# A change to a kernel

A Trainium2 kernel in Tile for eight cores. Each change is traced through the code before it is run; then its result is given, and at the end why.

## The inputs

From the reference program:

~~~python
kernel_name = 'mk_adaln_d1_jaxref_r8_cdbb3a'
~~~

The reference program's inputs, by name, type and shape, before any split over the cores:

~~~text
L0_attn_x: bfloat16 [4, 512, 256]
L0_attn_wq: bfloat16 [256, 256]
L0_attn_bq: bfloat16 [256]
L0_attn_wk: bfloat16 [256, 256]
L0_attn_bk: bfloat16 [256]
L0_attn_wv: bfloat16 [256, 256]
L0_attn_bv: bfloat16 [256]
L0_attn_wg: bfloat16 [256, 256]
L0_attn_bg: bfloat16 [256]
L0_attn_wo: bfloat16 [256, 256]
L0_attn_bo: bfloat16 [256]
L0_attn_gn_w: bfloat16 [256]
L0_attn_gn_b: bfloat16 [256]
L0_attn_gamma: bfloat16 [16]
L0_ffn_gate_kernel: bfloat16 [256, 8]
L0_ffn_w0_kernel: bfloat16 [8, 256, 512]
L0_ffn_w1_kernel: bfloat16 [8, 256, 512]
L0_ffn_wo_kernel: bfloat16 [8, 512, 256]
L0_c: bfloat16 [4, 256]
L0_wmod: bfloat16 [256, 1536]
~~~

## The kernel

This version passes the check below. Lines that stand in the diff are not repeated here, as marked.

~~~python
import concourse.bass as bass
import concourse.tile as tile
from concourse import mybir
from concourse.libnrt import (
    PhysicalAddress,
    get_dma_mask_from_physical,
    logical_to_physical_core_id,
)
F32 = mybir.dt.float32
BF = mybir.dt.bfloat16
I32 = mybir.dt.int32
U32 = mybir.dt.uint32
ALU = mybir.AluOpType
ACT = mybir.ActivationFunctionType
ENG = mybir.EngineType
EPS = 1e-5
def input_shard_spec():
    b = ("core_a", "core_b")
    spec = {"L0_attn_x": (b, None, None), "L0_c": (b, None)}
    for n in ("wq", "wk", "wv", "wg"):
        spec["L0_attn_" + n] = (None, "hbm")
    for n in ("bq", "bk", "bv", "bg", "gn_w", "gn_b", "gamma"):
        spec["L0_attn_" + n] = ("hbm",)
    return spec
def kernel(tc, ins, outs):
    nc = tc.nc
    A = {k.replace("L0_", "").replace("attn_", "").replace("ffn_", "f_"): v[:] for k, v in ins.items()}
    out = outs[0][:]
    pid = nc.partition_id()
    hh = pid % 2
    with (
        tc.sbuf_pool(name="cst", bufs=1) as cst,
        tc.sbuf_pool(name="wts", bufs=1) as wts,
# ... lines 34 to 222 stand in the diff
                    else:
# ... lines 224 to 233 stand in the diff
                    for i in range(4):
# ... lines 235 to 242 stand in the diff
                        nc.tensor.matmul(pr[:, cs], sb_[:, c - 1, :], qd[:, cs], start=True, stop=False)
# ... lines 244 to 276 stand in the diff
                pst = pp.tile([128, 2], F32, name="pst", tag="pp")
                nc.tensor.matmul(pst[:], bda[:], mv2[:], start=True, stop=True)
                gm = act.tile([128, 2], F32, name="gm")
                nc.vector.tensor_copy(gm[:], pst[:])
                ab = act.tile([128, 3], F32, name="ab")
# ... lines 282 to 287 stand in the diff
                nc.scalar.activation(rn[:, 0:256], pr[:, 0:256], ACT.Identity, bias=ab[:, 1:2], scale=ab[:, 0:1])
# ... lines 289 to 294 stand in the diff
                    pa = PhysicalAddress.from_phys(pp_, node_id=arm.node_id_4)
                    mask = get_dma_mask_from_physical(arm.pa.phys, pp_)
# ... lines 297 to 307 stand in the diff
                tc.manual_schedule(engines={ENG.PE}),
            ):
                st3 = act.tile([128, 2, 6], F32, name="st3")
                mv3 = act.tile([128, 2, 2], F32, name="mv3")
                rs3 = act.tile([128, 2], F32, name="rs3")
                xn2 = act.tile([128, 2, 256], BF, name="xn2")
                h2T = act.tile([128, 2, 256], BF, name="h2T")
                pt2 = pq2.tile([128, 2, 256], BF, name="pt2")
                for t in range(2):
                    nc.vector.bn_stats(st3[:, t, :], x1[:, t, :])
                    nc.vector.bn_aggr(mv3[:, t, :], st3[:, t, :])
                    nc.vector.tensor_scalar(rs3[:, t:t + 1], mv3[:, t, 1:2], EPS, None, ALU.add)
                    nc.gpsimd.tensor_tensor(rs3[:, t:t + 1], rs3[:, t:t + 1], mhalf[:, 0:1], ALU.pow)
                    nc.vector.tensor_scalar(xn2[:, t, :], x1[:, t, :], mv3[:, t, 0:1], rs3[:, t:t + 1], ALU.subtract, ALU.mult)
                    for k in range(2):
                        nc.tensor.transpose(pt2[:, k, t * 128:(t + 1) * 128], xn2[:, t, k * 128:(k + 1) * 128], ident[:])
                for k in range(2):
                    nc.scalar.activation(h2T[:, k, :], pt2[:, k, :], ACT.Identity, bias=modc[:, 4 + k:5 + k], scale=modc[:, 6 + k:7 + k])
                pl = pq2.tile([128, 2, 8], F32, name="pl")
                for t in range(2):
                    for k in range(2):
                        nc.tensor.matmul(pl[:, t, :], h2T[:, k, t * 128:(t + 1) * 128], gk[:, k, :], start=(k == 0), stop=(k == 1))
                lg = act.tile([128, 2, 8], F32, name="lg")
                nc.vector.tensor_copy(lg[:], pl[:])
                m8 = act.tile([128, 2, 8], F32, name="m8")
                i8 = act.tile([128, 2, 8], U32, name="i8")
                for t in range(2):
                    nc.vector.max(m8[:, t, :], lg[:, t, :])
                    nc.vector.max_index(i8[:, t, :], m8[:, t, :], lg[:, t, :])
                i8f = act.tile([128, 2, 2], F32, name="i8f")
                nc.vector.tensor_copy(i8f[:], i8[:, :, 0:2])
                dm = act.tile([128, 2], F32, name="dm")
                nc.vector.tensor_tensor(dm[:], m8[:, :, 0], m8[:, :, 1], ALU.subtract)
                th = act.tile([128, 2], F32, name="th")
                nc.scalar.activation(th[:], dm[:], ACT.Tanh, scale=0.5)
                w12 = act.tile([128, 2, 2], F32, name="w12")
                nc.vector.tensor_scalar(w12[:, :, 0], th[:], 0.5, 0.5, ALU.mult, ALU.add)
                nc.vector.tensor_scalar(w12[:, :, 1], th[:], -0.5, 0.5, ALU.mult, ALU.add)
                eq = act.tile([128, 2, 2, 8], F32, name="eq")
                for t in range(2):
                    nc.vector.tensor_tensor(eq[:, t], it8[:].unsqueeze(1).to_broadcast([128, 2, 8]),
                                            i8f[:, t, :].unsqueeze(2).to_broadcast([128, 2, 8]), ALU.is_equal)
                    nc.vector.tensor_tensor(eq[:, t], eq[:, t], w12[:, t, :].unsqueeze(2).to_broadcast([128, 2, 8]), ALU.mult)
                comb = act.tile([128, 2, 8], F32, name="comb")
                nc.vector.tensor_tensor(comb[:], eq[:, :, 0, :], eq[:, :, 1, :], ALU.add)
                acc = act.tile([128, 2, 256], F32, name="acc")
                for e in range(8):
                    inter = rot.tile([128, 4, 256], BF, name="inter")
                    for g in range(2):
                        p0 = pq1.tile([128, 2, 256], F32, name="p0")
                        p1 = pq1.tile([128, 2, 256], F32, name="p1")
                        for w, p in ((w0, p0), (w1, p1)):
                            for j in range(2):
                                m = (2 * g + j) * 128
                                for k in range(2):
                                    nc.tensor.matmul(p[:, j, :], w[:, e, k, m:m + 128], h2T[:, k, :], start=(k == 0), stop=(k == 1))
                        s0 = rot.tile([128, 2, 256], BF, name="s0")
                        nc.scalar.activation(s0[:], p0[:], ACT.Silu)
                        nc.vector.tensor_tensor(inter[:, 2 * g:2 * g + 2, :], p1[:], s0[:], ALU.mult)
                    py = pq2.tile([128, 2, 256], F32, name="py")
                    for t in range(2):
                        for m in range(4):
                            nc.tensor.matmul(py[:, t, :], inter[:, m, t * 128:(t + 1) * 128], w2[:, e, m, :], start=(m == 0), stop=(m == 3))
                        if e == 0:
                            nc.vector.tensor_scalar(acc[:, t, :], py[:, t, :], comb[:, t, e:e + 1], None, ALU.mult)
                        else:
                            nc.vector.scalar_tensor_tensor(acc[:, t, :], py[:, t, :], comb[:, t, e:e + 1], acc[:, t, :], ALU.mult, ALU.add)
                for t in range(2):
                    nc.vector.tensor_tensor(acc[:, t, :], acc[:, t, :], gab[:, 256:512], ALU.mult)
                    nc.vector.tensor_tensor(ob[:, t * 256:(t + 1) * 256], acc[:, t, :], x1[:, t, :], ALU.add)
            for arm in tc.SwitchCoreId([ENG.Pool]):
                me = arm.logical % 8
                root = arm.logical - me
                def m_of(r):
                    return get_dma_mask_from_physical(logical_to_physical_core_id(root + r, arm.node_id_4),
                                                      logical_to_physical_core_id(root, arm.node_id_4))
                pa = PhysicalAddress.from_phys(logical_to_physical_core_id(root, arm.node_id_4), node_id=arm.node_id_4)
                cc.remote_dma(F[:, me, :], ob[:], remote_sem=cc.sems[1], pid=pa.pnc, routing_id=pa.rid, dma_engine_mask=m_of(me))
                if me == 0:
                    cc.wait_inc(cc.sems[1], sum(bin(m_of(r)).count("1") for r in range(8)), acquire=[F[:]])
        ov = out.rearrange("b s d -> (b s) d").rearrange("(r t p) d -> p r t d", t=2, p=128)
        for r in range(4):
            (nc.sync if r % 2 else nc.scalar).dma_start(
                ov[:, 2 * r:2 * r + 2], F[:, 2 * r:2 * r + 2, :].rearrange("p r (t d) -> p r t d", t=2))
~~~

## The check

Each version is built for the chip and then run in the instruction-level simulator with its race detector on. The run must end, and the outputs must be finite and agree with the reference within bounds. A version can fail by a data race, a semaphore race, a deadlock, NaN or inf, wrong values, a read of memory that it has not written, or a refusal by the build. The simulator fills memory that was never written with NaN and refuses most reads of bytes that still belong to an earlier tile. Tile gives a tile its slot at its first write; tiles of one tag take their slots in the order in which the code first writes them, while other ready work may be reordered; a deadlock over slots is found when the kernel is built.

## Change 1, to the kernel above

~~~diff
--- before.py
+++ after.py
@@ -34,189 +34,200 @@
         tc.sbuf_pool(name="act", bufs=1) as act,
         tc.sbuf_pool(name="rot", bufs=2) as rot,
     ):
-        xb = act.tile([128, 4, 256], BF, name="xb")
-        xv = A["x"][0].rearrange("(t p) d -> p t d", p=128)
-        for h in range(2):
-            nc.sync.dma_start(xb[:, 2 * h:2 * h + 2, :], xv[:, 2 * h:2 * h + 2, :])
-        cT = cst.tile([128, 2], BF, name="cT")
-        nc.scalar.dma_start(cT[:], A["c"].rearrange("o (k p) -> p (o k)", p=128), allow_slow_non_contiguous=True)
-        wmod = wts.tile([128, 2, 1536], BF, name="wmod")
-        wmv = A["wmod"].rearrange("(k p) n -> p k n", p=128)
-        nc.scalar.dma_start(wmod[:, :, 0:512], wmv[:, :, 0:512])
-        wqT = wts.tile([128, 2, 128], BF, name="wqT")
-        wkv = wts.tile([128, 2, 256], BF, name="wkv")
-        wgT = wts.tile([128, 2, 128], BF, name="wgT")
         def wview(n):
             return A[n].rearrange("(k p) n -> p k n", p=128)
-        nc.sync.dma_start(wkv[:, :, 0:128], wview("wk"))
-        nc.sync.dma_start(wqT[:], wview("wq"))
-        nc.sync.dma_start(wkv[:, :, 128:256], wview("wv"))
-        nc.sync.dma_start(wgT[:], wview("wg"))
-        gcol = cst.tile([128, 1], BF, name="gcol")
-        growb = cst.tile([128, 8], BF, name="growb")
-        nc.gpsimd.dma_start(growb[:], A["gamma"].partition_broadcast(128))
-        gsrc = A["gamma"]
-        nc.gpsimd.dma_start(gcol[:], bass.AP(gsrc.tensor, gsrc.offset, [[1, 8], [0, 16], [1, 1]]),
-                            allow_slow_non_contiguous=True)
-        cols = cst.tile([128, 5], BF, name="cols")
-        for i, n in enumerate(("bq", "bk", "bg", "gn_w", "gn_b")):
-            nc.gpsimd.dma_start(cols[:, i:i + 1], A[n].rearrange("(p o) -> p o", o=1), allow_slow_non_contiguous=True)
-        brow = cst.tile([128, 256], BF, name="brow")
-        nc.vector.memset(brow[:], 0.0)
-        nc.gpsimd.dma_start(brow[0:1, 0:128], A["bk"].rearrange("(o n) -> o n", o=1))
-        nc.gpsimd.dma_start(brow[0:1, 128:256], A["bv"].rearrange("(o n) -> o n", o=1))
-        nc.sync.dma_start(wmod[:, :, 512:1536], wmv[:, :, 512:1536])
-        wo = wts.tile([128, 2, 256], BF, name="wo")
-        nc.sync.dma_start(wo[:, 0, :], A["wo"][bass.ds(hh * 128, 128), :])
-        nc.sync.dma_start(wo[:, 1, :], A["wo"][bass.ds(128 - hh * 128, 128), :])
-        xo = act.tile([128, 2, 256], BF, name="xo")
-        nc.sync.dma_start(xo[:], A["x"][0, bass.ds(hh * 256, 256), :].rearrange("(t p) d -> p t d", p=128))
-        bob = cst.tile([128, 256], BF, name="bob")
-        nc.gpsimd.dma_start(bob[:], A["bo"].partition_broadcast(128))
-        gk = wts.tile([128, 2, 8], BF, name="gk")
-        nc.gpsimd.dma_start(gk[:], A["f_gate_kernel"].rearrange("(k p) n -> p k n", p=128))
-        w0 = wts.tile([128, 8, 2, 512], BF, name="w0")
-        w1 = wts.tile([128, 8, 2, 512], BF, name="w1")
-        w2 = wts.tile([128, 8, 4, 256], BF, name="w2")
-        for e in range(8):
-            nc.sync.dma_start(w0[:, e], A["f_w0_kernel"][e].rearrange("(k p) n -> p k n", p=128))
-            nc.sync.dma_start(w1[:, e], A["f_w1_kernel"][e].rearrange("(k p) n -> p k n", p=128))
-            nc.sync.dma_start(w2[:, e], A["f_wo_kernel"][e].rearrange("(k p) n -> p k n", p=128))
-        ident = cst.tile([128, 128], BF, name="ident")
-        nc.vector.memset(ident[:], 1.0)
-        nc.gpsimd.affine_select(out=ident[:], in_=ident[:], pattern=[[1, 128]], compare_op=ALU.is_equal,
-                                fill=0.0, base=0, channel_multiplier=-1)
-        ones = cst.tile([128, 128], BF, name="ones")
-        nc.vector.memset(ones[:], 1.0)
-        bd = cst.tile([128, 128], BF, name="bd")
-        bda = cst.tile([128, 128], F32, name="bda")
-        for t, v in ((bd, 1.0), (bda, -1.0 / 16.0)):
-            tv = t[:].rearrange("p (a b) -> p a b", b=16)
-            nc.vector.memset(t[:], v)
-            nc.gpsimd.affine_select(out=tv, in_=tv, pattern=[[-16, 8], [0, 16]], compare_op=ALU.is_ge,
-                                    fill=0.0, base=0, channel_multiplier=1)
-            nc.gpsimd.affine_select(out=tv, in_=tv, pattern=[[16, 8], [0, 16]], compare_op=ALU.is_ge,
-                                    fill=0.0, base=15, channel_multiplier=-1)
-        mpar = cst.tile([128, 2], F32, name="mpar")
-        ipar = cst.tile([128, 2], I32, name="ipar")
-        nc.gpsimd.iota(ipar[:], pattern=[[0, 2]], base=0, channel_multiplier=1)
-        nc.vector.tensor_scalar(ipar[:], ipar[:], 4, 1, ALU.logical_shift_right, ALU.bitwise_and)
-        nc.vector.tensor_copy(mpar[:, 1:2], ipar[:, 0:1])
-        nc.vector.tensor_scalar(mpar[:, 0:1], mpar[:, 1:2], -1.0, 1.0, ALU.mult, ALU.add)
-        mhalf = cst.tile([128, 2], F32, name="mhalf")
-        nc.vector.memset(mhalf[:], -0.5)
-        it8 = cst.tile([128, 8], F32, name="it8")
-        nc.gpsimd.iota(it8[:], pattern=[[1, 8]], base=0, channel_multiplier=0, allow_small_or_imprecise_dtypes=True)
-        colf = cst.tile([128, 5], F32, name="colf")
-        nc.vector.tensor_copy(colf[:], cols[:])
-        gcf = cst.tile([128, 1], F32, name="gcf")
-        nc.vector.tensor_copy(gcf[:], gcol[:])
-        grf = cst.tile([128, 8], F32, name="grf")
-        nc.vector.tensor_copy(grf[:], growb[:])
-        D = cst.tile([128, 8, 128], BF, name="D")
-        gsc = cst.tile([128, 8, 128], F32, name="gsc")
-        nc.vector.tensor_copy(gsc[:], grf[:].unsqueeze(2).to_broadcast([128, 8, 128]))
-        nc.vector.memset(gsc[:, :, 0:1], 0.0)
-        idr = cst.tile([128, 8, 128], F32, name="idr")
-        nc.vector.memset(idr[:], 1.0)
-        nc.gpsimd.affine_select(out=idr[:], in_=idr[:], pattern=[[0, 8], [1, 128]], compare_op=ALU.is_equal,
-                                fill=0.0, base=0, channel_multiplier=-1)
-        nc.vector.tensor_tensor_scan(D[:].rearrange("p h n -> p (h n)"), gsc[:].rearrange("p h n -> p (h n)"),
-                                     idr[:].rearrange("p h n -> p (h n)"), 0.0, ALU.mult, ALU.add)
-        Dq = cst.tile([128, 128], F32, name="Dq")
-        zr = cst.tile([128, 128], F32, name="zr")
-        nc.vector.memset(zr[:], 0.0)
-        gcb = cst.tile([128, 128], F32, name="gcb")
-        nc.vector.tensor_copy(gcb[:], gcf[:].to_broadcast([128, 128]))
-        nc.vector.tensor_tensor_scan(Dq[:], gcb[:], zr[:], 1.0, ALU.mult, ALU.add)
-        dk8 = D[:, :, 127]
-        g128 = Dq[:, 127:128]
-        bqe = cst.tile([128, 2], F32, name="bqe")
-        nc.vector.tensor_scalar(bqe[:], mpar[:], colf[:, 0:1], None, ALU.mult)
-        vb = act.tile([128, 4, 8 * 128 + 128], BF, name="vb")
-        nc.gpsimd.memset(vb[:], 0.0)
-        F = act.tile([128, 8, 512], BF, name="F")
-        nc.gpsimd.memset(F[:], 0.0)
-        Gr = act.tile([128, 256], BF, name="Gr")
-        G = act.tile([128, 512], BF, name="G")
-        ob = act.tile([128, 512], BF, name="ob")
-        def vdiag(c):
-            base = vb[:, c, :]
-            return base[:, 0:8 * 144].rearrange("p (h x) -> p h x", x=144)[:, :, 0:16]
-        x1 = act.tile([128, 2, 256], F32, name="x1")
+        with tc.manual_schedule():
+            growb = cst.tile([128, 8], BF, name="growb")
+            nc.scalar.dma_start(growb[:], A["gamma"].partition_broadcast(128))
+            cT = cst.tile([128, 2], BF, name="cT")
+            nc.scalar.dma_start(cT[:], A["c"].rearrange("o (k p) -> p (o k)", p=128), allow_slow_non_contiguous=True)
+            wmod = wts.tile([128, 2, 1536], BF, name="wmod")
+            wmv = A["wmod"].rearrange("(k p) n -> p k n", p=128)
+            nc.scalar.dma_start(wmod[:, :, 0:512], wmv[:, :, 0:512])
+            xb = act.tile([128, 4, 256], BF, name="xb")
+            xv = A["x"][0].rearrange("(t p) d -> p t d", p=128)
+            for h in range(2):
+                nc.sync.dma_start(xb[:, 2 * h:2 * h + 2, :], xv[:, 2 * h:2 * h + 2, :])
+            wqT = wts.tile([128, 2, 128], BF, name="wqT")
+            wkv = wts.tile([128, 2, 256], BF, name="wkv")
+            wgT = wts.tile([128, 2, 128], BF, name="wgT")
+            nc.sync.dma_start(wkv[:, :, 0:128], wview("wk"))
+            nc.sync.dma_start(wqT[:], wview("wq"))
+            nc.sync.dma_start(wkv[:, :, 128:256], wview("wv"))
+            nc.sync.dma_start(wgT[:], wview("wg"))
+            brow = cst.tile([128, 256], BF, name="brow")
+            nc.vector.memset(brow[:].bitcast(U32), 0)
+            nc.sync.dma_start(brow[0:1, 0:128], A["bk"].rearrange("(o n) -> o n", o=1))
+            nc.sync.dma_start(brow[0:1, 128:256], A["bv"].rearrange("(o n) -> o n", o=1))
+            nc.sync.dma_start(wmod[:, :, 512:1536], wmv[:, :, 512:1536])
+            wo = wts.tile([128, 2, 256], BF, name="wo")
+            nc.sync.dma_start(wo[:, 0, :], A["wo"][bass.ds(hh * 128, 128), :])
+            nc.sync.dma_start(wo[:, 1, :], A["wo"][bass.ds(128 - hh * 128, 128), :])
+            xo = act.tile([128, 2, 256], BF, name="xo")
+            nc.sync.dma_start(xo[:], A["x"][0, bass.ds(hh * 256, 256), :].rearrange("(t p) d -> p t d", p=128))
+            w0 = wts.tile([128, 8, 2, 512], BF, name="w0")
+            w1 = wts.tile([128, 8, 2, 512], BF, name="w1")
+            w2 = wts.tile([128, 8, 4, 256], BF, name="w2")
+            bob = cst.tile([128, 256], BF, name="bob")
+            gk = wts.tile([128, 2, 8], BF, name="gk")
+            nc.vector.memset(bob[:].bitcast(U32), 0)
+            nc.sync.dma_start(bob[0:1, :], A["bo"].rearrange("(o n) -> o n", o=1))
+            nc.sync.dma_start(gk[:], A["f_gate_kernel"].rearrange("(k p) n -> p k n", p=128))
+            for e in range(8):
+                nc.sync.dma_start(w0[:, e], A["f_w0_kernel"][e].rearrange("(k p) n -> p k n", p=128))
+                nc.sync.dma_start(w1[:, e], A["f_w1_kernel"][e].rearrange("(k p) n -> p k n", p=128))
+                nc.sync.dma_start(w2[:, e], A["f_wo_kernel"][e].rearrange("(k p) n -> p k n", p=128))
+            idr = cst.tile([128, 8, 128], BF, name="idr")
+            nc.vector.memset(idr[:].rearrange("p h n -> p (h n)").bitcast(U32), 0x3F803F80)
+            ident = cst.tile([128, 128], BF, name="ident")
+            nc.vector.memset(ident[:], 1.0)
+            ones = cst.tile([128, 128], BF, name="ones")
+            nc.vector.memset(ones[:], 1.0)
+            nc.gpsimd.affine_select(out=idr[:], in_=idr[:], pattern=[[0, 8], [1, 128]], compare_op=ALU.is_equal,
+                                    fill=0.0, base=0, channel_multiplier=-1)
+            nc.gpsimd.affine_select(out=ident[:], in_=ident[:], pattern=[[1, 128]], compare_op=ALU.is_equal,
+                                    fill=0.0, base=0, channel_multiplier=-1)
+            ipar = cst.tile([128, 2], I32, name="ipar")
+            nc.gpsimd.iota(ipar[:], pattern=[[0, 2]], base=0, channel_multiplier=1)
+            cols = cst.tile([128, 6], BF, name="cols")
+            gsrc = A["gamma"]
+            for i, n in enumerate(("bq", "bk", "bg", "gn_w", "gn_b")):
+                nc.gpsimd.dma_start(cols[:, i:i + 1], A[n].rearrange("(p o) -> p o", o=1), allow_slow_non_contiguous=True)
+                if i == 1:
+                    nc.gpsimd.dma_start(cols[:, 5:6], bass.AP(gsrc.tensor, gsrc.offset, [[1, 8], [0, 16], [1, 1]]),
+                                        allow_slow_non_contiguous=True)
+            mhalf = cst.tile([128, 2], F32, name="mhalf")
+            nc.vector.memset(mhalf[:], -0.5)
+            it8 = cst.tile([128, 8], F32, name="it8")
+            nc.gpsimd.iota(it8[:], pattern=[[1, 8]], base=0, channel_multiplier=0, allow_small_or_imprecise_dtypes=True)
+            bd = cst.tile([128, 128], BF, name="bd")
+            nc.vector.memset(bd[:], 1.0)
+            bda = cst.tile([128, 128], F32, name="bda")
+            nc.vector.memset(bda[:], -1.0 / 16.0)
+            zr = cst.tile([128, 128], F32, name="zr")
+            nc.vector.memset(zr[:], 0.0)
+            vb = act.tile([128, 4, 8 * 128 + 128], BF, name="vb")
+            nc.vector.memset(vb[:, 0, :].bitcast(U32), 0)
+            Gr = act.tile([128, 256], BF, name="Gr")
+            G = act.tile([128, 512], BF, name="G")
+            ob = act.tile([128, 512], BF, name="ob")
+            F = act.tile([128, 8, 512], BF, name="F")
+            x1 = act.tile([128, 2, 256], F32, name="x1")
+            mpar = cst.tile([128, 2], F32, name="mpar")
+            nc.vector.tensor_scalar(ipar[:], ipar[:], 4, 1, ALU.logical_shift_right, ALU.bitwise_and)
+            nc.vector.tensor_copy(mpar[:, 1:2], ipar[:, 0:1])
+            nc.vector.tensor_scalar(mpar[:, 0:1], mpar[:, 1:2], -1.0, 1.0, ALU.mult, ALU.add)
+            D = cst.tile([128, 8, 128], BF, name="D")
+            gsc = cst.tile([128, 8, 128], BF, name="gsc")
+            sc = cst.tile([128, 2], BF, name="sc")
+            nc.scalar.activation(sc[:], cT[:], ACT.Silu)
+            def dscan(hs):
+                nc.vector.tensor_copy(gsc[:, hs, :], growb[:, hs].unsqueeze(2).to_broadcast([128, 4, 128]))
+                nc.vector.memset(gsc[:, hs, 0:1], 0.0)
+                nc.vector.tensor_tensor_scan(D[:, hs].rearrange("p h n -> p (h n)"), gsc[:, hs].rearrange("p h n -> p (h n)"),
+                                             idr[:, hs].rearrange("p h n -> p (h n)"), 0.0, ALU.mult, ALU.add)
+            dscan(slice(0, 4))
+            st = act.tile([128, 4, 6], F32, name="st")
+            mv = act.tile([128, 4, 2], F32, name="mv")
+            rs = act.tile([128, 4], F32, name="rs")
+            xn = act.tile([128, 4, 256], BF, name="xn")
+            for t in range(4):
+                nc.vector.bn_stats(st[:, t, :], xb[:, t, :])
+                nc.vector.bn_aggr(mv[:, t, :], st[:, t, :])
+                if t % 2:
+                    ts = slice(t - 1, t + 1)
+                    nc.vector.tensor_scalar(rs[:, ts], mv[:, ts, 1], EPS, None, ALU.add)
+                    nc.gpsimd.tensor_tensor(rs[:, ts], rs[:, ts], mhalf[:], ALU.pow)
+            scb = cst.tile([128, 2, 128], BF, name="scb")
+            nc.vector.tensor_copy(scb[:], sc[:].unsqueeze(2).to_broadcast([128, 2, 128]))
+            modc = cst.tile([128, 8], F32, name="modc")
+            def sel(t):
+                tv = t[:].rearrange("p (a b) -> p a b", b=16)
+                nc.gpsimd.affine_select(out=tv, in_=tv, pattern=[[-16, 8], [0, 16]], compare_op=ALU.is_ge,
+                                        fill=0.0, base=0, channel_multiplier=1)
+                nc.gpsimd.affine_select(out=tv, in_=tv, pattern=[[16, 8], [0, 16]], compare_op=ALU.is_ge,
+                                        fill=0.0, base=15, channel_multiplier=-1)
+            def vdiag(c):
+                return vb[:, c, 0:8 * 144].rearrange("p (h x) -> p h x", x=144)[:, :, 0:16]
+            dk8 = D[:, :, 127]
+            Dq = cst.tile([128, 128], F32, name="Dq")
+            g128 = Dq[:, 127:128]
+            colf = cst.tile([128, 6], F32, name="colf")
+            bqe = cst.tile([128, 2], F32, name="bqe")
+            hT = act.tile([128, 2, 512], BF, name="hT")
+            qeo = act.tile([128, 2, 512], BF, name="qeo")
+            qT = act.tile([128, 512], BF, name="qT")
+            qd = act.tile([128, 512], BF, name="qd")
+            kT = act.tile([128, 512], BF, name="kT")
+            gT = act.tile([128, 512], BF, name="gT")
+            kd = act.tile([128, 4, 128], BF, name="kd")
+            sb_ = act.tile([128, 3, 128], BF, name="sb_")
+            st2 = act.tile([128, 4, 6], F32, name="st2")
+            gab = act.tile([128, 512], F32, name="gab")
+            gsg = act.tile([128, 512], F32, name="gsg")
+            wos = wts.tile([128, 2, 256], BF, name="wos")
+            bog = act.tile([128, 256], BF, name="bog")
         with tc.collective(replica_groups=[list(range(8))], shared_outs=[Gr[:], F[:]], sems=2) as cc:
             with (
                 tc.psum_pool(name="ps1", bufs=1) as ps1,
-                tc.psum_pool(name="pp", bufs=2) as pp,
-                tc.manual_schedule(engines={ENG.PE}),
+                tc.psum_pool(name="pp", bufs=3) as pp,
+                tc.manual_schedule(),
             ):
-                sc = cst.tile([128, 2], BF, name="sc")
-                nc.scalar.activation(sc[:], cT[:], ACT.Silu)
-                scb = cst.tile([128, 2, 128], BF, name="scb")
-                nc.vector.tensor_copy(scb[:], sc[:].unsqueeze(2).to_broadcast([128, 2, 128]))
-                st = act.tile([128, 4, 6], F32, name="st")
-                mv = act.tile([128, 4, 2], F32, name="mv")
-                rs = act.tile([128, 4], F32, name="rs")
-                xn = act.tile([128, 4, 256], BF, name="xn")
-                for t in range(4):
-                    nc.vector.bn_stats(st[:, t, :], xb[:, t, :])
-                    nc.vector.bn_aggr(mv[:, t, :], st[:, t, :])
-                    if t % 2:
-                        ts = slice(t - 1, t + 1)
-                        nc.vector.tensor_scalar(rs[:, ts], mv[:, ts, 1], EPS, None, ALU.add)
-                        nc.gpsimd.tensor_tensor(rs[:, ts], rs[:, ts], mhalf[:], ALU.pow)
-                        for u in (t - 1, t):
-                            nc.vector.tensor_scalar(xn[:, u, :], xb[:, u, :], mv[:, u, 0:1], rs[:, u:u + 1], ALU.subtract, ALU.mult)
-                pm = pp.tile([128, 8], F32, name="pm", tag="pp")
-                modc = cst.tile([128, 8], F32, name="modc")
+                psc = ps1.tile([128, 4, 512], F32, name="psc")
+                am = [rot.tile([128, 8, 128], BF, name="am%d" % c, tag="am") for c in range(4)]
+                s3 = [rot.tile([128, 256], BF, name="s3%d" % c, tag="s3") for c in range(4)]
                 def modcols(j0, offs):
+                    pm = pp.tile([128, 4], F32, name="pm%d" % j0, tag="pp")
                     for j, off in enumerate(offs):
                         for k in range(2):
-                            nc.tensor.matmul(pm[:, j0 + j:j0 + j + 1], wmod[:, k, off:off + 128], sc[:, k:k + 1],
+                            nc.tensor.matmul(pm[:, j:j + 1], wmod[:, k, off:off + 128], sc[:, k:k + 1],
                                              start=(k == 0), stop=(k == 1))
+                    nc.vector.tensor_copy(modc[:, j0:j0 + 2], pm[:, 0:2])
+                    nc.vector.tensor_scalar_add(modc[:, j0 + 2:j0 + 4], pm[:, 2:4], 1.0)
+                for i in range(9):
+                    nc.tensor.matmul(psc[:, i % 4, 0:256].rearrange("p (a n) -> p a n", a=2), ones[:],
+                                     ones[:].unsqueeze(1).to_broadcast([128, 2, 128]), start=True, stop=True)
                 modcols(0, (0, 128, 256, 384))
-                nc.vector.tensor_copy(modc[:, 0:2], pm[:, 0:2])
-                nc.vector.tensor_scalar_add(modc[:, 2:4], pm[:, 2:4], 1.0)
-                hT = act.tile([128, 2, 512], BF, name="hT")
-                qeo = act.tile([128, 2, 512], BF, name="qeo")
-                qd = act.tile([128, 512], BF, name="qd")
-                kT = act.tile([128, 512], BF, name="kT")
-                gT = act.tile([128, 512], BF, name="gT")
-                kd = act.tile([128, 4, 128], BF, name="kd")
-                for h in range(2):
-                    hs = slice(h * 256, h * 256 + 256)
-                    pt = pp.tile([128, 2, 256], BF, name="pt", tag="pt")
+                hs_ = [slice(0, 256), slice(256, 512)]
+                def norm(h):
+                    for u in (2 * h, 2 * h + 1):
+                        nc.vector.tensor_scalar(xn[:, u, :], xb[:, u, :], mv[:, u, 0:1], rs[:, u:u + 1], ALU.subtract, ALU.mult)
+                def transp(h):
+                    pt = pp.tile([128, 2, 256], BF, name="pt%d" % h, tag="pp")
                     for t in range(2):
                         for k in range(2):
                             nc.tensor.transpose(pt[:, k, t * 128:(t + 1) * 128], xn[:, 2 * h + t, k * 128:(k + 1) * 128], ident[:])
-                    for k in range(2):
-                        nc.scalar.activation(hT[:, k, hs], pt[:, k, :], ACT.Identity, bias=modc[:, k:k + 1], scale=modc[:, 2 + k:3 + k])
-                    pk = pp.tile([128, 256], F32, name="pk", tag="pp")
-                    for k in range(2):
-                        nc.tensor.matmul(pk[:], wkv[:, k, 0:128], hT[:, k, hs], start=(k == 0), stop=(k == 1))
-                    nc.scalar.activation(kT[:, hs], pk[:], ACT.Identity, bias=colf[:, 1:2])
-                    pq = pp.tile([128, 256], F32, name="pq", tag="pp")
-                    for k in range(2):
-                        nc.tensor.matmul(pq[:], wqT[:, k, :], hT[:, k, hs], start=(k == 0), stop=(k == 1))
+                    nc.scalar.activation(hT[:, 0, hs_[h]], pt[:, 0, :], ACT.Identity, bias=modc[:, 0:1], scale=modc[:, 2:3])
+                    nc.vector.tensor_scalar(hT[:, 1, hs_[h]], pt[:, 1, :], modc[:, 3:4], modc[:, 1:2], ALU.mult, ALU.add)
+                def projk(h):
+                    pk = pp.tile([128, 256], F32, name="pk%d" % h, tag="pp")
+                    for k in range(2):
+                        nc.tensor.matmul(pk[:], wkv[:, k, 0:128], hT[:, k, hs_[h]], start=(k == 0), stop=(k == 1))
+                    nc.vector.tensor_scalar(kT[:, hs_[h]], pk[:], colf[:, 1:2], None, ALU.add)
+                def projq(h):
+                    pq = pp.tile([128, 256], F32, name="pq%d" % h, tag="pp")
+                    for k in range(2):
+                        nc.tensor.matmul(pq[:], wqT[:, k, :], hT[:, k, hs_[h]], start=(k == 0), stop=(k == 1))
                     for par in range(2):
-                        nc.scalar.activation(qeo[:, par, hs], pq[:], ACT.Identity, bias=bqe[:, par:par + 1], scale=mpar[:, par:par + 1])
-                    nc.vector.scalar_tensor_tensor(qd[:, hs].rearrange("p (c n) -> p c n", n=128), pq[:].rearrange("p (c n) -> p c n", n=128),
+                        nc.scalar.activation(qeo[:, par, hs_[h]], pq[:], ACT.Identity, bias=bqe[:, par:par + 1], scale=mpar[:, par:par + 1])
+                    nc.vector.scalar_tensor_tensor(qd[:, hs_[h]].rearrange("p (c n) -> p c n", n=128), pq[:].rearrange("p (c n) -> p c n", n=128),
                                                    colf[:, 0:1], Dq[:].unsqueeze(1).to_broadcast([128, 2, 128]), ALU.add, ALU.mult)
-                    for c in (2 * h, 2 * h + 1):
-                        pkv = pp.tile([128, 256], F32, name="pkv", tag="pp")
-                        for k in range(2):
-                            nc.tensor.matmul(pkv[:], hT[:, k, c * 128:(c + 1) * 128], wkv[:, k, :], start=(k == 0), stop=False)
-                        nc.tensor.matmul(pkv[:], ones[:], brow[:], start=False, stop=True)
-                        nc.scalar.activation(vdiag(c), pkv[:, 128:256].rearrange("p (h x) -> p h x", x=16), ACT.Copy)
+                def projkv(c):
+                    pkv = pp.tile([128, 256], F32, name="pkv%d" % c, tag="pp")
+                    for k in range(2):
+                        nc.tensor.matmul(pkv[:], hT[:, k, c * 128:(c + 1) * 128], wkv[:, k, :], start=(k == 0), stop=False)
+                    nc.tensor.matmul(pkv[:], ones[:], brow[:], start=False, stop=True)
+                    nc.scalar.activation(vdiag(c), pkv[:, 128:256].rearrange("p (h x) -> p h x", x=16), ACT.Copy)
+                    if c < 3:
                         nc.vector.tensor_tensor(kd[:, c, :].rearrange("p (h x) -> p h x", x=16), pkv[:, 0:128].rearrange("p (h x) -> p h x", x=16),
                                                 dk8.unsqueeze(2).to_broadcast([128, 8, 16]), ALU.mult)
-                    pg = pp.tile([128, 256], F32, name="pg", tag="pp")
-                    for k in range(2):
-                        nc.tensor.matmul(pg[:], wgT[:, k, :], hT[:, k, hs], start=(k == 0), stop=(k == 1))
-                    nc.scalar.activation(gT[:, hs], pg[:], ACT.Silu, bias=colf[:, 2:3])
-                sb_ = act.tile([128, 3, 128], BF, name="sb_")
-                for c in range(3):
-                    pu = pp.tile([128, 128], F32, name="pu", tag="pp")
+                def projg(h):
+                    pg = pp.tile([128, 256], F32, name="pg%d" % h, tag="pp")
+                    for k in range(2):
+                        nc.tensor.matmul(pg[:], wgT[:, k, :], hT[:, k, hs_[h]], start=(k == 0), stop=(k == 1))
+                    nc.scalar.activation(gT[:, hs_[h]], pg[:], ACT.Silu, bias=colf[:, 2:3])
+                def state(c):
+                    pu = pp.tile([128, 128], F32, name="pu%d" % c, tag="pp")
                     nc.tensor.matmul(pu[:], kd[:, c, :], vdiag(c), start=True, stop=True)
                     if c == 0:
                         nc.vector.tensor_tensor(sb_[:, 0, :], pu[:], bd[:], ALU.mult)
@@ -224,10 +235,6 @@
                         um = rot.tile([128, 128], F32, name="um")
                         nc.vector.tensor_tensor(um[:], pu[:], bd[:], ALU.mult)
                         nc.vector.scalar_tensor_tensor(sb_[:, c, :], sb_[:, c - 1, :], g128, um[:], ALU.mult, ALU.add)
-                psc = ps1.tile([128, 4, 512], F32, name="psc")
-                pr = pp.tile([128, 512], F32, name="pr", tag="pt")
-                st2 = act.tile([128, 4, 6], F32, name="st2")
-                am = [rot.tile([128, 8, 128], BF, name="am%d" % c, tag="am") for c in range(4)]
                 def scores(c):
                     cs = slice(c * 128, (c + 1) * 128)
                     o = (c % 2) * 256
@@ -235,8 +242,10 @@
                         r = slice(32 * i, 32 * i + 32)
                         nc.tensor.matmul(psc[:, i, o:o + 256].rearrange("p (a n) -> p a n", a=2), kT[r, cs], qeo[r, :, cs], start=True, stop=True,
                                          tile_position=(32 * i, 0))
-                    nc.vector.tensor_tensor(am[c][:].rearrange("p (i a) n -> p i (a n)", a=2), psc[:, :, o:o + 256],
-                                            D[:].rearrange("p (i a) n -> p i (a n)", a=2), ALU.mult)
+                    nc.scalar.activation(s3[c][:], psc[:, 3, o:o + 256], ACT.Copy)
+                    nc.vector.tensor_tensor(am[c][:, 0:6, :].rearrange("p (i a) n -> p i (a n)", a=2), psc[:, 0:3, o:o + 256],
+                                            D[:, 0:6, :].rearrange("p (i a) n -> p i (a n)", a=2), ALU.mult)
+                    nc.gpsimd.tensor_tensor(am[c][:, 6:8, :].rearrange("p a n -> p (a n)"), s3[c][:], D[:, 6:8, :].rearrange("p a n -> p (a n)"), ALU.mult)
                 def retn(c):
                     cs = slice(c * 128, (c + 1) * 128)
                     if c:
@@ -244,33 +253,48 @@
                     for h in range(8):
                         nc.tensor.matmul(pr[:, cs], vb[:, c, h * 128:(h + 1) * 128], am[c][:, h, :], start=(c == 0 and h == 0), stop=(h == 7))
                     nc.vector.bn_stats(st2[:, c, :], pr[:, cs])
+                pr = ps1.tile([128, 512], F32, name="pr")
+                norm(0)
+                transp(0)
+                norm(1)
+                nc.vector.tensor_copy(colf[:], cols[:])
+                nc.vector.tensor_scalar(bqe[:], mpar[:], colf[:, 0:1], None, ALU.mult)
+                projk(0)
+                nc.vector.tensor_tensor_scan(Dq[:], colf[:, 5:6].to_broadcast([128, 128]), zr[:], 1.0, ALU.mult, ALU.add)
+                projq(0)
+                transp(1)
+                dscan(slice(4, 8))
                 scores(0)
+                projkv(0)
+                nc.vector.memset(vb[:, 1, :].bitcast(U32), 0)
+                sel(bd)
+                projkv(1)
+                projk(1)
+                projq(1)
                 scores(1)
+                state(0)
+                nc.gpsimd.memset(vb[:, 2:4, :].rearrange("p c n -> p (c n)").bitcast(U32), 0)
                 retn(0)
+                projkv(2)
+                projkv(3)
                 scores(2)
+                state(1)
                 retn(1)
+                projg(0)
                 scores(3)
-                retn(2)
-                retn(3)
                 pgm = pp.tile([128, 512], F32, name="pgm", tag="pp")
                 for g, off in enumerate((512, 1280)):
                     for k in range(2):
                         nc.tensor.matmul(pgm[:, g * 256:(g + 1) * 256], scb[:, k, :], wmod[:, k, off:off + 256], start=(k == 0), stop=(k == 1))
-                gab = act.tile([128, 512], F32, name="gab")
-                gsg = act.tile([128, 512], F32, name="gsg")
+                nc.scalar.activation(gab[:], pgm[:], ACT.Abs, scale=2.0)
                 nc.vector.tensor_scalar(gsg[:], pgm[:], 0.0, 0.5, ALU.is_ge, ALU.subtract)
-                nc.scalar.activation(gab[:], pgm[:], ACT.Abs, scale=2.0)
-                nc.gpsimd.tensor_scalar(gab[:], gab[:], 0.5, None, ALU.max)
-                nc.gpsimd.tensor_tensor(gab[:], gab[:], gsg[:], ALU.mult)
-                modcols(4, (768, 896, 1024, 1152))
-                nc.vector.tensor_copy(modc[:, 4:6], pm[:, 4:6])
-                nc.vector.tensor_scalar_add(modc[:, 6:8], pm[:, 6:8], 1.0)
-                wos = wts.tile([128, 2, 256], BF, name="wos")
+                nc.vector.scalar_tensor_tensor(gab[:], gab[:], 0.5, gsg[:], ALU.max, ALU.mult)
+                state(2)
+                sel(bda)
                 nc.gpsimd.tensor_tensor(wos[:], wo[:], gab[:, 0:256].unsqueeze(1).to_broadcast([128, 2, 256]), ALU.mult)
-                xres = act.tile([128, 2, 256], F32, name="xres")
-                bog = act.tile([128, 256], F32, name="bog")
-                nc.gpsimd.tensor_tensor(bog[:], bob[:], gab[:, 0:256], ALU.mult)
-                nc.gpsimd.tensor_tensor(xres[:], xo[:], bog[:].unsqueeze(1).to_broadcast([128, 2, 256]), ALU.add)
+                retn(2)
+                projg(1)
+                retn(3)
                 mv2 = act.tile([128, 2], F32, name="mv2")
                 nc.vector.bn_aggr(mv2[:], st2[:])
                 nc.vector.scalar_tensor_tensor(mv2[:, 1:2], mv2[:, 0:1], mv2[:, 0:1], mv2[:, 1:2], ALU.mult, ALU.add)
@@ -282,6 +306,7 @@
                 nc.vector.scalar_tensor_tensor(ab[:, 2:3], gm[:, 0:1], gm[:, 0:1], gm[:, 1:2], ALU.mult, ALU.add)
                 nc.vector.tensor_scalar(ab[:, 2:3], ab[:, 2:3], -1.0, EPS, ALU.mult, ALU.add)
                 nc.gpsimd.tensor_tensor(ab[:, 2:3], ab[:, 2:3], mhalf[:, 0:1], ALU.pow)
+                nc.gpsimd.tensor_tensor(bog[:], bob[:], gab[:, 0:256], ALU.mult)
                 nc.vector.tensor_tensor(ab[:, 0:1], ab[:, 2:3], colf[:, 3:4], ALU.mult)
                 nc.vector.scalar_tensor_tensor(ab[:, 1:2], gm[:, 0:1], ab[:, 0:1], colf[:, 4:5], ALU.mult, ALU.add)
                 rn = act.tile([128, 512], BF, name="rn")
@@ -289,6 +314,7 @@
                 nc.vector.tensor_scalar(rn[:, 256:512], pr[:, 256:512], ab[:, 0:1], ab[:, 1:2], ALU.mult, ALU.add)
                 nc.vector.tensor_tensor(G[:, 256:512], rn[:, 256:512], gT[:, 256:512], ALU.mult)
                 nc.vector.tensor_tensor(G[:, 0:256], rn[:, 0:256], gT[:, 0:256], ALU.mult)
+                modcols(4, (768, 896, 1024, 1152))
                 for arm in tc.SwitchCoreId([ENG.Pool]):
                     peer = arm.logical ^ 1
                     pp_ = logical_to_physical_core_id(peer, arm.node_id_4)
@@ -297,11 +323,13 @@
                     o = (peer % 2) * 256
                     cc.remote_dma(Gr[:], G[:, o:o + 256], remote_sem=cc.sems[0], pid=pa.pnc, routing_id=pa.rid, dma_engine_mask=mask)
                     cc.wait_inc(cc.sems[0], bin(mask).count("1"), acquire=[Gr[:]])
-                pa2 = pp.tile([128, 2, 256], F32, name="pa2", tag="pt")
-                for t in range(2):
-                    nc.tensor.matmul(pa2[:, t, :], G[:, bass.ds(hh * 256 + t * 128, 128)], wos[:, 0, :], start=True, stop=False)
+                nc.gpsimd.memset(F[:].rearrange("p r n -> p (r n)").bitcast(U32), 0)
+                pa2 = pp.tile([128, 2, 256], F32, name="pa2", tag="pp")
+                for t in range(2):
+                    nc.tensor.matmul(pa2[:, t, :], ones[:], bog[:], start=True, stop=False)
+                    nc.tensor.matmul(pa2[:, t, :], G[:, bass.ds(hh * 256 + t * 128, 128)], wos[:, 0, :], start=False, stop=False)
                     nc.tensor.matmul(pa2[:, t, :], Gr[:, t * 128:(t + 1) * 128], wos[:, 1, :], start=False, stop=True)
-                    nc.vector.tensor_tensor(x1[:, t, :], pa2[:, t, :], xres[:, t, :], ALU.add)
+                    nc.vector.tensor_tensor(x1[:, t, :], pa2[:, t, :], xo[:, t, :], ALU.add)
             with (
                 tc.psum_pool(name="pq1", bufs=2) as pq1,
                 tc.psum_pool(name="pq2", bufs=1) as pq2,
~~~

### Trace

1. The diff, in order.
- Preamble: put under `tc.manual_schedule()`. The DMAs are reordered. `brow`, `bob` and `vb[:, 0, :]` are zeroed through U32 views, `idr` becomes BF, and `cols` grows to 6 columns. The old `nc.gpsimd.memset(F[:], 0.0)` goes.
- Collective body: `pp` has 3 slots, `pr` moves to `ps1`, and all engines follow code order. Nine warm-up matmuls into `psc` are added, with helpers `norm`, `transp`, `projk`, `projq`, `projkv`, `projg` and `state`.
- `scores`: split over ACT (`s3`), DVE and Pool. `xres` is gone, and `bog` becomes BF.
- Tail: `modcols(4, ...)` moves before the exchange. `nc.gpsimd.memset(F[:]...bitcast(U32), 0)` is placed after `cc.wait_inc(cc.sems[0], ...)`. `pa2` starts from `ones` x `bog`.

2. PSUM space. `psc` is 4 x 512 x 4 bytes = 4 banks, and `pr` is 512 x 4 = 1 bank. The largest `pp` tile is 2 KiB, so 3 slots are 3 banks. The total is 8 of 8, which fits.

3. Does full code order with 3 `pp` slots lock up? First trips: `pm0`, `pt0`, `pk0`. Then `pq0` takes the slot of `pm0`, whose two DVE reads come earlier in code. Middle: `pu0` follows `pq1`, and every earlier tile is read inside its own helper. Last: `pgm`, `pu2`, `pg1`, `pst`, `pm4`, `pa2`, each with its readers written before the next but two. For `am`, `scores(2)` needs the slot of `am[0]`, and `retn(0)` stands before it; `scores(3)` needs `am[1]`, and `retn(1)` stands before it. `s3` turns over in the same way through the Pool multiply. Code order satisfies every wait, so there is no cycle.

4. Is the `idr` fill exact? `memset(..., 0x3F803F80)` writes a U32 word. The Trainium skill's page on DVE scalar operands says that an immediate is fp32. The set bits of 0x3F803F80 run from bit 29 to bit 7, 23 bits, so fp32 holds it and the word is two bf16 ones. The `affine_select` then leaves 1 only where n = p.

5. Are `D` and `Dq` complete before use? `dscan(slice(0, 4))` runs in the preamble and `dscan(slice(4, 8))` before `scores(0)`. Each half sets `gsc[:, hs, 0:1]` to 0, so no head leaks into the next. `dk8` is first read in `projkv(0)`, after both halves. `Dq` scans `colf[:, 5:6]`, written by `tensor_copy(colf[:], cols[:])`; `cols[:, 5:6]` is filled by the gamma DMA at i = 1. All six columns are written, and the scan precedes `projq(0)`.

6. `vb` zeros: chunk 0 in the preamble, chunk 1 before `projkv(1)`, chunks 2 and 3 on Pool before `projkv(2)`. `vdiag(c)` covers 8 x 144 = 1152 columns, the row's width. Each `retn(c)` reads a chunk already zeroed and filled.

7. `kd` is now written only for c < 3; `state` runs for c = 0, 1, 2. `retn(1)` reads `sb_[:, 0]`, `retn(2)` reads `sb_[:, 1]`, and `retn(3)` reads `sb_[:, 2]`, with `state(0)`, `state(1)`, `state(2)` each earlier. `sel(bd)` precedes `state(0)`, and `sel(bda)` precedes `pst`.

8. Bank sharing. ACT reads bank 3 of `psc` and DVE reads banks 0 to 2, while PE's next `scores` writes the other 256 columns of the same banks. These tile accesses are tracked by bank, so the pairs are serialised. `transp` reads one `pt` bank from ACT and DVE, covered likewise. The warm-ups write columns 0:256 and nothing reads them; `scores` overwrites with `start=True`. In `scores`, row tile i always uses bank i, so its different row tiles never share a bank. Pool's multiply takes `s3` and `D`, both SBUF, which respects its lack of PSUM access.

9. Does the bias survive? `bob` is zero except row 0, which holds `bo`. `bog` is therefore nonzero only in row 0, and `ones`.T @ `bog` gives that row on all partitions. `pa2` at t = 0 opens with `start=True`, adds two products and stops; t = 1 then does the same in the other 1 KiB. The second start clears bits, not data, and group 0 is finished. `x1` adds `xo`. The bias values agree apart from a bf16 rounding of `bog`. `modcols(4, ...)` writes columns 4:8 from a fresh 4-column tile, as the MoE part expects.

10. Now `F`. Its other writers are `cc.remote_dma(F[:, me, :], ob[:], remote_sem=cc.sems[1], ...)`, run by each of cores 0 to 7 into the root's copy. Before, the root zeroed `F` before `tc.collective(... shared_outs=[Gr[:], F[:]] ...)` was entered, so the entry came after the fill. Now the fill is issued inside, on Pool, after `cc.wait_inc(cc.sems[0], bin(mask).count("1"), acquire=[Gr[:]])`.

11. Which order joins core 2's write and core 0's fill? On core 0 the wait on `sems[0]` counts the DMA of `peer = arm.logical ^ 1`, core 1. Core 2 exchanges only with core 3. Core 2 then runs its MoE and sends `F[:, 2, :]` to core 0. No printed wait on core 2 depends on core 0 having passed its `memset`. Core 1 does not help either: its `Gr` comes from core 0's send, which core 0 issues before the fill. Cores 1 to 7 are all unordered with it.

12. Could the local tracker or `sems[1]` close it? Local tracking orders only core 0's own accesses, and the final wait on `sems[1]` orders arrivals before the output DMAs. Neither holds a remote sender back until the fill. The collective's entry is ahead of the fill in code. The line that places the handshake of `shared_outs` is inside the builder and not printed; a handshake at entry says only that earlier work is done. If core 0 lagged, say on core 1's late data, zeros would also land over rows already delivered.

13. Weighing. Steps 2 to 9 close with the lines named. The one open place is the `F` fill on the root against seven remote writes. In usual timing the MoE separates them by a long stretch, so values would probably come out right, but a race detector goes by order, and no printed wait supplies it. The forecast is a data race on `F`; a handshake emitted after the fill is the remaining route to a pass.

Verdict before the run: it fails with a data race (chance of passing: 27 in 100).

### Result

The version failed with a data race.

~~~text
concourse.bass_interp.WorkerRaceCondition: Worker process crashed during simulation: 1 (exit code 1)
Worker 1 raised bass_rust.RaceCondition: Multi-core race on F_205: prior op issued by core 0, current op issued by core 1 (detected on core 0)
WRITE(F_205) without proper synchronization with prior op WRITE(F_205) which is core 0 Pool instruction #30, but this WRITE is only synchronized with core 0 Pool instructions through #28.
Prior Instruction I-1520 :  PL Memset out=[dt.uint32@F_205_set:[[2048, 128], [1, 2048]]] mode=Const constant=0  update:S[Pool_88]++1 layer=timed_kernel
Current Instruction I-1911 :  PL RemoteDMAHostgenTriggerAnt wait:S[monotonic_255]>=R[Pool_monotonic_255_cnt] out=[dt.bfloat16@F_205_set+512:[[4096, 128], [1, 512]]] in=[dt.bfloat16@ob_204_set:[[512, 128], [1, 512]]] local_sem_update=SyncUpdate(sync_type='semaphore', id=125, ant_name='DMAHOSTGEN2_88', update_mode='sem-add-imm', update_value=16, update_reg=None) dma_engine_masks=[65535] alu_ops=[0] n_srcs=[1] n_dsts=[1] dst_core_ids=[4] dst_routing_ids=[0] dst_write_sems=[102] dst_write_sem_names=['collective_1_88'] src_core_ids=[256] src_read_sems=[256] src_read_sem_names=['']  layer=timed_kern [cut]
Prior Instruction Traceback:
File "kernel.py", line 326, in kernel
nc.gpsimd.memset(F[:].rearrange("p r n -> p (r n)").bitcast(U32), 0)
Current Instruction Traceback:
File "kernel.py", line 413, in kernel
cc.remote_dma(F[:, me, :], ob[:], remote_sem=cc.sems[1], pid=pa.pnc, routing_id=pa.rid, dma_engine_mask=m_of(me))
~~~

## Trying a fix

Steps 10 to 12 found this fault. The prior write is the `memset` of `F`, core 0 Pool instruction #30; the current write is core 1's `cc.remote_dma(F[:, me, :], ...)`, ordered only after #28. The fill must precede `tc.collective`, which orders it before all senders.

~~~diff
--- before.py
+++ after.py
@@ -168,4 +168,5 @@
             wos = wts.tile([128, 2, 256], BF, name="wos")
             bog = act.tile([128, 256], BF, name="bog")
+            nc.gpsimd.memset(F[:].rearrange("p r n -> p (r n)").bitcast(U32), 0)
         with tc.collective(replica_groups=[list(range(8))], shared_outs=[Gr[:], F[:]], sems=2) as cc:
             with (
@@ -324,5 +325,4 @@
                     cc.remote_dma(Gr[:], G[:, o:o + 256], remote_sem=cc.sems[0], pid=pa.pnc, routing_id=pa.rid, dma_engine_mask=mask)
                     cc.wait_inc(cc.sems[0], bin(mask).count("1"), acquire=[Gr[:]])
-                nc.gpsimd.memset(F[:].rearrange("p r n -> p (r n)").bitcast(U32), 0)
                 pa2 = pp.tile([128, 2, 256], F32, name="pa2", tag="pp")
                 for t in range(2):
~~~

The U32 fill now ends the preamble, ahead of the entry to `tc.collective`, the same order that the passing version had. `F` is still zeroed on every core, so the output DMAs read written bytes. `F` is already a tile of `act` with one slot, so no space is added, and the Pool order gains no wait on later work. The remaining risk is a second fault that the race hid, such as the bf16 `bog` moving values outside the bounds. Chance of passing: 87 in 100.

The patched version passed the check.

The pass confirms that the seven senders' writes are ordered after the fill once it ends the preamble; the patched version was not run on a chip. The two hunks were tested only together. The patch cures the fault and keeps the U32 view, but gives up the late place of the fill on Pool. The cause's "The fill must precede `tc.collective`" is too strong: an order from the fill to each sender is what is needed. Other places in the preamble after `F = act.tile(...)` would likely serve too.

## Why change 1 failed

The rule, from the message: a remote write has to be ordered after the prior write to the same bytes. Before the change, the fill stood ahead of `with tc.collective(... shared_outs=[Gr[:], F[:]] ...)`, and that order protected the rows of `F`. Inside, `cc.wait_inc(cc.sems[0], ..., acquire=[Gr[:]])` announces a count and holds accesses to `Gr`, not `F`. The entry handshake itself is not printed.

On a chip only the checker objects: the eight-expert block lies between the exchange and the sends, so the fill would normally finish long before (not run).

The trace in hindsight. The forecast before the run was right. Steps 10 and 11 decided it: the fill came after the collective's entry and no printed line tells a sender that it is done. The message confirms this for core 1; for cores 2 to 7 it stays reasoning, not run.

Step 12 is false in "If core 0 lagged, say on core 1's late data": `cc.wait_inc` executes nothing and acquires only `Gr`, so the fill of `F` does not wait for core 1's data. Step 12's handshake doubt rested on builder lines that are not printed; the failing run settles that no handshake ordered the late fill before core 1's write, and the patched version's pass shows that the early fill is covered. Step 1's "`modcols(4, ...)` moves before the exchange" is inexact: the call already stood ahead of the exchange, and it only moved later, to directly before it; nothing in the verdict rests on this.

To carry over. When a change moves a local write to a buffer in `shared_outs` from before a collective's entry to inside it, look for an order between that write and each peer's remote write. A `cc.wait_inc` that stands before the local write on the writing core tells no peer that the write is done.
